# A change to a kernel

A Trainium2 kernel in Tile. Each change is traced through the code before it is run; then its result is given, and at the end why.

## The inputs

The reference program's inputs, by name, type and shape:

~~~text
x: float32 [16, 64, 64, 128]
L0_conv_wf0: float32 [128, 128]
L0_conv_uf0: float32 [128, 128]
L0_conv_bf0: float32 [128]
L0_conv_wf1: float32 [128, 128]
L0_conv_uf1: float32 [128, 128]
L0_conv_bf1: float32 [128]
L0_conv_wi: float32 [128, 128]
L0_conv_ui: float32 [128, 128]
L0_conv_bi: float32 [128]
L0_conv_wo: float32 [128, 128]
L0_conv_uo: float32 [128, 128]
L0_conv_bo: float32 [128]
L0_conv_wc: float32 [128, 128]
L0_conv_uc: float32 [128, 128]
L0_conv_bc: float32 [128]
L1_conv_in_w: float32 [512, 128]
L1_conv_conv_w: float32 [256, 4]
L1_conv_conv_b: float32 [256]
L1_conv_x_w: float32 [40, 256]
L1_conv_dt_w: float32 [256, 8]
L1_conv_dt_b: float32 [256]
L1_conv_A_log: float32 [256, 16]
L1_conv_D: float32 [256]
L1_conv_out_w: float32 [128, 256]
~~~

## The kernel

This version passes the check below.

~~~python
from contextlib import ExitStack
import concourse.bass as bass
import concourse.tile as tile
from concourse import mybir
from concourse._compat import with_exitstack
from concourse.masks import make_identity
F32 = mybir.dt.float32
AF = mybir.ActivationFunctionType
ALU = mybir.AluOpType
PSUM = bass.MemoryType.PSUM
DRAM = bass.MemoryType.DRAM
P = 128
B, HH, WW, C = 16, 64, 64, 128
L = HH * WW
GROUP = 4
GN_EPS = 1e-5
DI, NS, RANK, TAPS = 256, 16, 8, 4
NH = DI // P
NDBL = RANK + 2 * NS
T = 512
NCH = L // T
PAD = TAPS - 1
NB = T // P
HB = B // 2
GI = P // HB
def bc(ap, axis, n):
    ap = ap.unsqueeze(axis)
    shape = list(ap.shape)
    shape[axis] = n
    return ap.to_broadcast(shape)
@with_exitstack
def conv_preact_kernel(ctx: ExitStack, tc: tile.TileContext, a: dict):
    nc = tc.nc
    x, out = a["x"], a["out"]
    const = ctx.enter_context(tc.tile_pool(name="const", bufs=1))
    dram = ctx.enter_context(tc.tile_pool(name="dram", bufs=1, space=DRAM))
    x1 = dram.tile([B * L, C], F32, name="x1")
    ident = const.tile([P, P], F32, name="ident")
    make_identity(nc, ident)
    eps = const.tile([P, 1], F32, name="eps")
    nc.vector.memset(eps, GN_EPS)
    gavg = const.tile([P, P // GROUP, GROUP], F32, name="gavg")
    gsum = const.tile([P, P // GROUP], F32, name="gsum")
    nc.vector.tensor_reduce(
        gsum, ident.rearrange("p (g k) -> p g k", k=GROUP), mybir.AxisListType.X, ALU.add
    )
    nc.vector.tensor_scalar_mul(gavg, bc(gsum, 2, GROUP), 1.0 / GROUP)
    gavg = gavg.rearrange("p g k -> p (g k)")
    def group_norm(pool, psum, mv, n, tag):
        pm = psum.tile([P, n], F32, name=f"pm_{tag}", tag="misc")
        nc.tensor.matmul(pm, lhsT=gavg, rhs=mv[:, :, 0], start=True, stop=True)
        mean = pool.tile([P, n], F32, name=f"mean_{tag}", tag="gn_mean")
        nc.vector.tensor_copy(mean, pm)
        dev = pool.tile([P, n], F32, name=f"dev_{tag}", tag="gn_dev")
        nc.vector.tensor_sub(dev, mv[:, :, 0], mean)
        sq = pool.tile([P, n], F32, name=f"sq_{tag}", tag="gn_sq")
        nc.vector.tensor_mul(sq, dev, dev)
        nc.vector.tensor_add(sq, sq, mv[:, :, 1])
        pv = psum.tile([P, n], F32, name=f"pv_{tag}", tag="misc")
        nc.tensor.matmul(pv, lhsT=gavg, rhs=sq, start=True, stop=True)
        std = pool.tile([P, n], F32, name=f"std_{tag}", tag="gn_std")
        nc.scalar.activation(std, pv, AF.Sqrt, bias=eps)
        scale = pool.tile([P, n], F32, name=f"scale_{tag}", tag="gn_scale")
        nc.vector.reciprocal(scale, std)
        shift = pool.tile([P, n], F32, name=f"shift_{tag}", tag="gn_shift")
        nc.vector.scalar_tensor_tensor(shift, mean, -1.0, scale, ALU.mult, ALU.mult)
        return scale, shift
    layer0(tc, a, const, ident, group_norm, x, x1)
    layer1(tc, a, const, ident, group_norm, x1, out)
def layer0(tc, a, const, ident, group_norm, x, x1):
    nc = tc.nc
    gates = ["f0", "f1", "i", "o", "c"]
    with ExitStack() as ctx:
        wp = ctx.enter_context(tc.tile_pool(name="l0w", bufs=1))
        xp = ctx.enter_context(tc.tile_pool(name="l0x", bufs=8))
        gp = ctx.enter_context(tc.tile_pool(name="l0g", bufs=2))
        psum = ctx.enter_context(tc.tile_pool(name="l0p", bufs=3, space=PSUM))
        SB = 8
        mv = wp.tile([P, B, 2], F32, name="mv")
        for b in range(B):
            stats = gp.tile([P, NCH, 6], F32, name=f"stats_{b}", tag="stats")
            xb = x[b].rearrange("h w c -> (h w) c").rearrange("(p n) c -> p n c", p=P)
            for q in range(L // P // SB):
                xs = xp.tile([P, SB, C], F32, name=f"xs_{b}_{q}", tag="xs", bufs=4)
                nc.sync.dma_start(xs, xb[:, q * SB : (q + 1) * SB, :])
                for g in range(SB // NB):
                    pt = psum.tile([P, T], F32, name=f"ps_{b}_{q}_{g}", tag="misc")
                    for j in range(NB):
                        nc.tensor.transpose(pt[:, j * P : (j + 1) * P], xs[:, g * NB + j, :], ident)
                    nc.vector.bn_stats(stats[:, q * (SB // NB) + g, :], pt)
            nc.vector.bn_aggr(mv[:, b, :], stats.rearrange("p n s -> p (n s)"))
        w_sb = wp.tile([P, 5, C], F32, name="w_sb")
        u_sb = wp.tile([P, 5, C], F32, name="u_sb")
        b_sb = wp.tile([P, 5], F32, name="b_sb")
        for n, g in enumerate(gates):
            nc.scalar.dma_start(w_sb[:, n, :], a[f"L0_conv_w{g}"])
            nc.scalar.dma_start(u_sb[:, n, :], a[f"L0_conv_u{g}"])
            nc.scalar.dma_start(b_sb[:, n : n + 1], a[f"L0_conv_b{g}"].unsqueeze(1))
        scale, shift = group_norm(wp, psum, mv, B, "l0")
        state = {}
        for w in range(2):
            for s in "hc":
                for par in range(2):
                    t = wp.tile([P, HH + 1, HB], F32, name=f"{s}_{w}_{par}")
                    nc.vector.memset(t, 0.0)
                    state[s, w, par] = t
        def rows_of(t, w, k, i, m):
            return bass.AP(
                t.tensor,
                t.offset + w * HB * L * C + i * (WW - 1) * C + k * C,
                [[(WW - 1) * C, m], [L * C, HB], [1, C]],
            )
        def blocks_of(n):
            return [(g, min(GI, n - g * GI)) for g in range(-(-n // GI))]
        def load(k, w):
            lo, hi = max(0, k - (WW - 1)), min(HH - 1, k)
            n = hi - lo + 1
            nm = f"{k}_{w}"
            xl = xp.tile([P, T // P, C], F32, name=f"xl_{nm}", tag="xl")
            for g, m in blocks_of(n):
                nc.sync.dma_start(xl[: m * HB, g, :], rows_of(x, w, k, lo + g * GI, m))
            pt = psum.tile([P, T], F32, name=f"pt_{nm}", tag="misc")
            for g, m in blocks_of(n):
                r = m * HB
                nc.tensor.transpose(pt[:, g * P : g * P + r], xl[:r, g, :], ident[:r, :r])
            xn = gp.tile([P, HH, HB], F32, name=f"xn_{nm}", tag="xn", bufs=3)
            xv = xn[:, :n, :]
            nc.vector.tensor_mul(
                xv,
                pt[:, : n * HB].rearrange("p (i b) -> p i b", b=HB),
                bc(scale[:, w * HB : (w + 1) * HB], 1, n),
            )
            nc.vector.tensor_add(xv, xv, bc(shift[:, w * HB : (w + 1) * HB], 1, n))
            return k, w, lo, n, nm, xl, xv
        def cell(loaded):
            k, w, lo, n, nm, _, xv = loaded
            cols = n * HB
            hp, cp = state["h", w, (k + 1) % 2], state["c", w, (k + 1) % 2]
            hn, cn = state["h", w, k % 2], state["c", w, k % 2]
            up, left = slice(lo, lo + n), slice(lo + 1, lo + 1 + n)
            hs = gp.tile([P, HH, HB], F32, name=f"hs_{nm}", tag="hs")
            nc.vector.tensor_add(hs[:, :n, :], hp[:, up, :], hp[:, left, :])
            rec = [hp[:, up, :], hp[:, left, :]] + [hs[:, :n, :]] * 3
            act = []
            for gi, g in enumerate(gates):
                pg = psum.tile([P, T], F32, name=f"pg_{g}_{nm}", tag="gate", bufs=5)
                pgv = pg[:, :cols]
                nc.tensor.matmul(pgv, lhsT=w_sb[:, gi, :], rhs=xv, start=True, stop=False)
                nc.tensor.matmul(pgv, lhsT=u_sb[:, gi, :], rhs=rec[gi], start=False, stop=True)
                ag = gp.tile([P, HH, HB], F32, name=f"a_{g}_{nm}", tag=f"a_{g}")
                agv = ag[:, :n, :]
                nc.scalar.activation(
                    agv.rearrange("p i b -> p (i b)"),
                    pgv,
                    AF.Tanh if g == "c" else AF.Sigmoid,
                    bias=b_sb[:, gi : gi + 1],
                )
                act.append(agv)
            f0, f1, it, ot, cand = act
            nc.gpsimd.tensor_mul(f0, f0, cp[:, up, :])
            nc.vector.tensor_mul(f1, f1, cp[:, left, :])
            nc.vector.tensor_mul(it, it, cand)
            nc.vector.tensor_add(f0, f0, f1)
            nc.vector.tensor_add(cn[:, left, :], f0, it)
            nc.scalar.activation(cand, cn[:, left, :], AF.Tanh)
            nc.vector.tensor_mul(hn[:, left, :], ot, cand)
        def store(loaded):
            k, w, lo, n, nm, xl, _ = loaded
            hv = state["h", w, k % 2][:, lo + 1 : lo + 1 + n, :].rearrange("p i b -> p (i b)")
            ph = psum.tile([P, T // P, C], F32, name=f"ph_{nm}", tag="misc")
            for g, m in blocks_of(n):
                r = m * HB
                nc.tensor.transpose(ph[:r, g, :], hv[:, g * P : g * P + r], ident)
            full = n // GI
            if full:
                nc.vector.tensor_add(xl[:, :full, :], ph[:, :full, :], xl[:, :full, :])
            if n % GI:
                r = (n % GI) * HB
                nc.vector.tensor_add(xl[:r, full, :], ph[:r, full, :], xl[:r, full, :])
            for g, m in blocks_of(n):
                nc.scalar.dma_start(rows_of(x1, w, k, lo + g * GI, m), xl[: m * HB, g, :])
        steps = [(k, w) for k in range(HH + WW - 1) for w in range(2)]
        before, now = None, load(*steps[0])
        for n in range(len(steps)):
            after = load(*steps[n + 1]) if n + 1 < len(steps) else None
            cell(now)
            if before:
                store(before)
            before, now = now, after
        store(before)
def layer1(tc, a, const, ident, group_norm, x1, out):
    nc = tc.nc
    with ExitStack() as ctx:
        wp = ctx.enter_context(tc.tile_pool(name="l1w", bufs=1))
        xp = ctx.enter_context(tc.tile_pool(name="l1x", bufs=2))
        gp = ctx.enter_context(tc.tile_pool(name="l1g", bufs=2))
        cp = ctx.enter_context(tc.tile_pool(name="l1c", bufs=2))
        vp = ctx.enter_context(tc.tile_pool(name="l1v", bufs=1))
        sp = ctx.enter_context(tc.tile_pool(name="l1s", bufs=2))
        psum = ctx.enter_context(tc.tile_pool(name="l1p", bufs=2, space=PSUM))
        def halves(name, n):
            t = wp.tile([P, NH, n], F32, name=f"{name}_sb")
            src = a[f"L1_conv_{name}"]
            if len(src.shape) == 1:
                src = src.unsqueeze(1)
            nc.scalar.dma_start(t, src.rearrange("(h p) n -> p h n", p=P))
            return t
        in_wT = wp.tile([P, 2 * DI], F32, name="in_wT")
        nc.scalar.dma_start(in_wT, a["L1_conv_in_wT"])
        dt_wT = wp.tile([RANK, DI], F32, name="dt_wT")
        nc.scalar.dma_start(dt_wT, a["L1_conv_dt_wT"])
        x_wT = halves("x_wT", NDBL)
        out_wT = halves("out_wT", C)
        conv_w, conv_b = halves("conv_w", TAPS), halves("conv_b", 1)
        dt_b, dvec = halves("dt_b", 1), halves("D", 1)
        amat = halves("A_log", NS)
        nc.scalar.activation(amat, amat, AF.Exp)
        nc.vector.tensor_scalar_mul(amat, amat, -1.0)
        sel = wp.tile([NDBL, 2 * NS, P], F32, name="sel")
        nc.vector.tensor_copy(sel, bc(ident[:NDBL, RANK:NDBL], 2, P))
        xT = vp.tile([P, L], F32, name="xT")
        xpre = vp.tile([P, NH, L + 2 * PAD], F32, name="xpre")
        zs = vp.tile([P, NH, L], F32, name="zs")
        yf = vp.tile([P, NH, L], F32, name="yf")
        nc.vector.memset(xpre[:, :, :PAD], 0.0)
        nc.vector.memset(xpre[:, :, PAD + L :], 0.0)
        carry = wp.tile([P, 2, NH, NS], F32, name="carry")
        def tokens(t, b, c):
            r = b * L + c * T
            return t[r : r + T, :].rearrange("(j p) c -> p j c", p=P)
        def order(b):
            both = [[(0, c) for c in range(NCH)], [(1, c) for c in reversed(range(NCH))]]
            return both[b % 2] + both[1 - b % 2]
        norm = {}
        def read(b, c):
            if b not in norm:
                norm[b] = gp.tile([P, NCH, 6], F32, name=f"st_{b}", tag="stats")
            xl = xp.tile([P, NB, C], F32, name=f"xl_{b}_{c}", tag="xl")
            nc.sync.dma_start(xl, tokens(x1, b, c))
            pt = psum.tile([P, T], F32, name=f"pt_{b}_{c}", tag="misc")
            for j in range(NB):
                nc.tensor.transpose(pt[:, j * P : (j + 1) * P], xl[:, j, :], ident)
            nc.scalar.copy(xT[:, c * T : (c + 1) * T], pt)
            nc.vector.bn_stats(norm[b][:, c, :], xT[:, c * T : (c + 1) * T])
        def normal(b):
            mv = gp.tile([P, 1, 2], F32, name=f"mv_{b}", tag="mv")
            nc.vector.bn_aggr(mv[:, 0, :], norm[b].rearrange("p n s -> p (n s)"))
            norm[b] = group_norm(gp, psum, mv, 1, f"l1_{b}")
        def project(b, c):
            scale, shift = norm[b]
            sl = slice(c * T, (c + 1) * T)
            nc.vector.tensor_scalar(xT[:, sl], xT[:, sl], scale, shift, ALU.mult, ALU.add)
            for m in range(2 * NH):
                pp = psum.tile([P, T], F32, name=f"pp_{b}_{c}_{m}", tag="misc")
                nc.tensor.matmul(
                    pp, lhsT=in_wT[:, m * P : (m + 1) * P], rhs=xT[:, sl], start=True, stop=True
                )
                if m < NH:
                    nc.scalar.copy(xpre[:, m, PAD + c * T : PAD + (c + 1) * T], pp)
                else:
                    nc.scalar.activation(zs[:, m - NH, sl], pp, AF.Silu)
        def prepare(b, d, c, tiles):
            nm = f"{b}_{d}_{c}"
            xc = cp.tile([P, NH, T], F32, name=f"xc_{nm}", tag="xc")
            dbl = cp.tile([NDBL, T], F32, name=f"dbl_{nm}", tag="dbl")
            dt = cp.tile([P, NH, T], F32, name=f"dt_{nm}", tag="dt")
            dtx = cp.tile([P, NH, T], F32, name=f"dtx_{nm}", tag="dtx")
            tiles.update(xc=xc, dbl=dbl, dt=dt, dtx=dtx)
            acc = sp.tile([P, NH, T], F32, name=f"acc_{nm}", tag="acc", bufs=1)
            tap = sp.tile([P, NH, T], F32, name=f"tap_{nm}", tag="tap", bufs=1)
            for k in range(TAPS):
                t0 = c * T + (k if d == 0 else 2 * PAD - k)
                for h in range(NH):
                    nc.gpsimd.tensor_scalar(
                        (acc if k == 0 else tap)[:, h, :],
                        xpre[:, h, t0 : t0 + T],
                        conv_w[:, h, k : k + 1],
                        conv_b[:, h, :] if k == 0 else 0.0,
                        ALU.mult,
                        ALU.add,
                    )
                if k:
                    nc.gpsimd.tensor_add(acc, acc, tap)
                yield
            yield
            nc.scalar.activation(xc, acc, AF.Silu)
            yield
            pd = psum.tile([NDBL, T], F32, name=f"pd_{nm}", tag="misc")
            for h in range(NH):
                nc.tensor.matmul(
                    pd, lhsT=x_wT[:, h, :], rhs=xc[:, h, :], start=(h == 0), stop=(h == NH - 1)
                )
            nc.scalar.copy(dbl, pd)
            yield
            e = sp.tile([P, NH, T], F32, name=f"e_{nm}", tag="acc", bufs=1)
            u = sp.tile([P, NH, T], F32, name=f"u_{nm}", tag="tap", bufs=1)
            for h in range(NH):
                pv = psum.tile([P, T], F32, name=f"pv_{nm}_{h}", tag="misc")
                nc.tensor.matmul(
                    pv, lhsT=dt_wT[:, h * P : (h + 1) * P], rhs=dbl[:RANK, :], start=True, stop=True
                )
                nc.scalar.activation(e[:, h, :], pv, AF.Abs, bias=dt_b[:, h, :])
                nc.vector.tensor_scalar(dt[:, h, :], pv, dt_b[:, h, :], 0.0, ALU.add, ALU.max)
            yield
            nc.scalar.activation(e, e, AF.Exp, scale=-1.0)
            nc.gpsimd.tensor_scalar(u, e, 1.0, 1.0, ALU.mult, ALU.add)
            yield
            nc.scalar.activation(dtx, u, AF.Ln)
            nc.gpsimd.tensor_scalar(u, u, 1.0, -1.0, ALU.mult, ALU.add)
            nc.gpsimd.tensor_sub(e, e, u)
            yield
            nc.gpsimd.tensor_add(e, e, dtx)
            nc.gpsimd.tensor_add(dt, dt, e)
            yield
            yield
            yield
            nc.vector.tensor_mul(dtx, dt, xc)
            yield
            for h in range(NH):
                nc.gpsimd.tensor_scalar(
                    xc[:, h, :], xc[:, h, :], dvec[:, h, :], 0.0, ALU.mult, ALU.add
                )
        def scan(b, n, tiles, aside):
            d, c = order(b)[n]
            first, second = n % NCH == 0, n >= NCH
            nm = f"{b}_{d}_{c}"
            rev = slice(None, None, -1 if d else 1)
            last = 0 if d else T - 1
            py = [
                psum.tile([P, T], F32, name=f"py_{nm}_{h}", tag=f"py{h}", bufs=1) for h in range(NH)
            ]
            def rows(s):
                both = []
                for k, t in enumerate(("pb", "pc")):
                    pt = psum.tile([P, T], F32, name=f"{t}_{nm}_{s}", tag=t)
                    nc.tensor.matmul(
                        pt, lhsT=sel[:, k * NS + s, :], rhs=tiles["dbl"], start=True, stop=True
                    )
                    both.append(bc(pt, 1, NH))
                return both
            ahead = rows(0)
            for s in range(NS):
                brow, crow = ahead
                da = sp.tile([P, NH, T], F32, name=f"da_{nm}_{s}", tag="da")
                for h in range(NH):
                    nc.scalar.activation(
                        da[:, h, :], tiles["dt"][:, h, :], AF.Exp, scale=amat[:, h, s : s + 1]
                    )
                dbx = sp.tile([P, NH, T], F32, name=f"dbx_{nm}_{s}", tag="dbx", bufs=3)
                nc.vector.tensor_mul(dbx, tiles["dtx"], brow)
                hst = sp.tile([P, NH, T], F32, name=f"hst_{nm}_{s}", tag="hst")
                for h in range(NH):
                    nc.vector.tensor_tensor_scan(
                        hst[:, h, rev],
                        da[:, h, rev],
                        dbx[:, h, rev],
                        0.0 if first else carry[:, d, h, s : s + 1],
                        ALU.mult,
                        ALU.add,
                    )
                nc.gpsimd.tensor_copy(carry[:, d, :, s : s + 1], hst[:, :, last : last + 1])
                if s + 1 < NS:
                    ahead = rows(s + 1)
                nc.vector.tensor_mul(dbx, hst, crow)
                for h in range(NH):
                    nc.tensor.matmul(
                        py[h], lhsT=ident, rhs=dbx[:, h, :], start=(s == 0), stop=(s == NS - 1)
                    )
                aside(s)
            sl = slice(c * T, (c + 1) * T)
            y = yf[:, :, sl]
            for h in range(NH):
                if second:
                    nc.vector.tensor_add(y[:, h, :], y[:, h, :], py[h])
                else:
                    nc.scalar.copy(y[:, h, :], py[h])
            nc.gpsimd.tensor_add(y, y, tiles["xc"])
            if not second:
                return
            nc.gpsimd.tensor_mul(y, y, zs[:, :, sl])
            xr = xp.tile([P, NB, C], F32, name=f"xr_{nm}", tag="xr")
            nc.sync.dma_start(xr, tokens(x1, b, c))
            po = psum.tile([P, NB, C], F32, name=f"po_{nm}", tag="misc")
            for j in range(NB):
                for h in range(NH):
                    nc.tensor.matmul(
                        po[:, j, :],
                        lhsT=y[:, h, j * P : (j + 1) * P],
                        rhs=out_wT[:, h, :],
                        start=(h == 0),
                        stop=(h == NH - 1),
                    )
            nc.vector.tensor_add(xr, xr, po)
            nc.sync.dma_start(tokens(out, b, c), xr)
        def project_aside(b, n):
            if n == 0 and b > 0:
                project(b, order(b - 1)[-1][1])
            elif n > NCH and b + 1 < B:
                project(b + 1, order(b)[n - 1][1])
        def read_aside(b, n):
            if b + 1 < B:
                if 0 < n <= NCH:
                    read(b + 1, n - 1)
                if n == NCH:
                    normal(b + 1)
        for c in range(NCH):
            read(0, c)
        normal(0)
        for c in range(NCH):
            project(0, c)
        tiles = {}
        for _ in prepare(0, *order(0)[0], tiles):
            pass
        for b in range(B):
            for n in range(2 * NCH):
                following = {}
                parts = iter(())
                if (b, n) != (B - 1, 2 * NCH - 1):
                    nb, nn = (b, n + 1) if n + 1 < 2 * NCH else (b + 1, 0)
                    parts = prepare(nb, *order(nb)[nn], following)
                def aside(s):
                    if s == 1:
                        read_aside(b, n)
                    if s == 5:
                        project_aside(b, n)
                    next(parts, None)
                scan(b, n, tiles, aside)
                for _ in parts:
                    pass
                tiles = following
_TRANSPOSED = ["in_w", "x_w", "dt_w", "out_w"]
_SHAPE = (B, HH, WW, C)
def kernel(**inputs):
    import numpy as _np
    import concourse.bacc as _bacc
    from concourse.bass_utils import run_bass_kernel_spmd as _run
    nc = _bacc.Bacc("TRN2", target_bir_lowering=False, num_devices=1)
    arrays, args = {}, {}
    for name, v in inputs.items():
        v = _np.asarray(v)
        if name.removeprefix("L1_conv_") in _TRANSPOSED:
            name, v = name + "T", v.T
        v = _np.ascontiguousarray(v)
        arrays[f"in_{name}_dram"] = v
        args[name] = nc.dram_tensor(
            f"in_{name}_dram", v.shape, mybir.dt.from_np(v.dtype), kind="ExternalInput"
        ).ap()
    got = nc.dram_tensor("out_0_dram", (B * L, C), F32, kind="ExternalOutput").ap()
    args["out"] = got
    with tile.TileContext(nc) as tc:
        conv_preact_kernel(tc, args)
    r = _run(nc, [arrays], core_ids=[0])
    return r.results[0]["out_0_dram"].reshape(_SHAPE)
~~~

## The check

Each version is built for the chip and then run in the instruction-level simulator with its race detector on. The run must end, and the outputs must be finite and agree with the reference within bounds. A version can fail by a data race, a semaphore race, a deadlock, NaN or inf, wrong values, a read of memory that it has not written, or a refusal by the build. The simulator fills memory that was never written with NaN and refuses most reads of bytes that still belong to an earlier tile. Tile gives a tile its slot at its first write; tiles of one tag take their slots in the order in which the code first writes them, while other ready work may be reordered; a deadlock over slots is found when the kernel is built.

## Change 1, to the kernel above

~~~diff
--- before.py
+++ after.py
@@ -197,7 +197,8 @@
         cp = ctx.enter_context(tc.tile_pool(name="l1c", bufs=2))
         vp = ctx.enter_context(tc.tile_pool(name="l1v", bufs=1))
         sp = ctx.enter_context(tc.tile_pool(name="l1s", bufs=2))
-        psum = ctx.enter_context(tc.tile_pool(name="l1p", bufs=2, space=PSUM))
+        dp = ctx.enter_context(tc.tile_pool(name="l1d", bufs=3, space=DRAM))
+        psum = ctx.enter_context(tc.tile_pool(name="l1p", bufs=1, space=PSUM))
         def halves(name, n):
             t = wp.tile([P, NH, n], F32, name=f"{name}_sb")
             src = a[f"L1_conv_{name}"]
@@ -211,223 +212,376 @@
         nc.scalar.dma_start(dt_wT, a["L1_conv_dt_wT"])
         x_wT = halves("x_wT", NDBL)
         out_wT = halves("out_wT", C)
-        conv_w, conv_b = halves("conv_w", TAPS), halves("conv_b", 1)
+        conv_b = halves("conv_b", 1)
         dt_b, dvec = halves("dt_b", 1), halves("D", 1)
         amat = halves("A_log", NS)
         nc.scalar.activation(amat, amat, AF.Exp)
         nc.vector.tensor_scalar_mul(amat, amat, -1.0)
-        sel = wp.tile([NDBL, 2 * NS, P], F32, name="sel")
-        nc.vector.tensor_copy(sel, bc(ident[:NDBL, RANK:NDBL], 2, P))
-        xT = vp.tile([P, L], F32, name="xT")
-        xpre = vp.tile([P, NH, L + 2 * PAD], F32, name="xpre")
-        zs = vp.tile([P, NH, L], F32, name="zs")
+        wk = wp.tile([P, TAPS, DI], F32, name="wk")
+        cw = sp.tile([P, NH, T], F32, name="cw", tag="hst", bufs=3)
+        cwv = cw.rearrange("p h t -> p (h t)")[:, : DI * TAPS]
+        cw_src = a["L1_conv_conv_w"]
+        nc.scalar.dma_start(cwv, bass.AP(cw_src.tensor, cw_src.offset, [[0, P], [1, DI * TAPS]]))
+        for k in range(TAPS):
+            nc.vector.tensor_mul(
+                wk[:, k, :], in_wT[:, :DI], cwv.rearrange("p (d k) -> p k d", k=TAPS)[:, k, :]
+            )
+        sel = wp.tile([NDBL, NS, P], F32, name="sel")
+        nc.vector.tensor_copy(sel, bc(ident[:NDBL, RANK + NS : NDBL], 2, P))
+        xT = []
+        for i in range(2):
+            t = vp.tile([P, L + 2 * PAD], F32, name=f"xT{i}")
+            nc.vector.memset(t[:, :PAD], 0.0)
+            nc.vector.memset(t[:, PAD + L :], 0.0)
+            xT.append(t)
         yf = vp.tile([P, NH, L], F32, name="yf")
-        nc.vector.memset(xpre[:, :, :PAD], 0.0)
-        nc.vector.memset(xpre[:, :, PAD + L :], 0.0)
         carry = wp.tile([P, 2, NH, NS], F32, name="carry")
         def tokens(t, b, c):
             r = b * L + c * T
             return t[r : r + T, :].rearrange("(j p) c -> p j c", p=P)
-        def order(b):
-            both = [[(0, c) for c in range(NCH)], [(1, c) for c in reversed(range(NCH))]]
-            return both[b % 2] + both[1 - b % 2]
+        order = [(0, c) for c in range(NCH)] + [(1, c) for c in reversed(range(NCH))]
+        NP = len(order)
+        CG = 4
+        POOL_C = (1, 4, 7, 9, 11, 13)
+        def misc(name):
+            return psum.tile([P, T], F32, name=name, tag="misc")
         norm = {}
-        def read(b, c):
+        raw = {}
+        def read_load(b, c):
+            xl = xp.tile([P, NB, C], F32, name=f"xl_{b}_{c}", tag="xl")
+            nc.sync.dma_start(xl, tokens(x1, b, c))
+            raw[b, c] = xl
+        def read_turn(b, c):
             if b not in norm:
                 norm[b] = gp.tile([P, NCH, 6], F32, name=f"st_{b}", tag="stats")
-            xl = xp.tile([P, NB, C], F32, name=f"xl_{b}_{c}", tag="xl")
-            nc.sync.dma_start(xl, tokens(x1, b, c))
-            pt = psum.tile([P, T], F32, name=f"pt_{b}_{c}", tag="misc")
+            xl = raw.pop((b, c))
+            pt = misc(f"pt_{b}_{c}")
             for j in range(NB):
                 nc.tensor.transpose(pt[:, j * P : (j + 1) * P], xl[:, j, :], ident)
-            nc.scalar.copy(xT[:, c * T : (c + 1) * T], pt)
-            nc.vector.bn_stats(norm[b][:, c, :], xT[:, c * T : (c + 1) * T])
+            dst = xT[b % 2][:, PAD + c * T : PAD + (c + 1) * T]
+            nc.scalar.copy(dst, pt)
+            nc.vector.bn_stats(norm[b][:, c, :], dst)
         def normal(b):
             mv = gp.tile([P, 1, 2], F32, name=f"mv_{b}", tag="mv")
             nc.vector.bn_aggr(mv[:, 0, :], norm[b].rearrange("p n s -> p (n s)"))
             norm[b] = group_norm(gp, psum, mv, 1, f"l1_{b}")
-        def project(b, c):
+        def normalise(b, c):
             scale, shift = norm[b]
-            sl = slice(c * T, (c + 1) * T)
-            nc.vector.tensor_scalar(xT[:, sl], xT[:, sl], scale, shift, ALU.mult, ALU.add)
-            for m in range(2 * NH):
-                pp = psum.tile([P, T], F32, name=f"pp_{b}_{c}_{m}", tag="misc")
+            dst = xT[b % 2][:, PAD + c * T : PAD + (c + 1) * T]
+            nc.scalar.activation(dst, dst, AF.Identity, bias=shift, scale=scale)
+        class Pass:
+            def __init__(self, b, n):
+                self.b, self.n = b, n
+                self.d, self.c = order[n]
+                self.second = n >= NCH
+                self.first = n % NCH == 0
+                self.nm = f"{b}_{n}"
+                self.rev = slice(None, None, -1 if self.d else 1)
+                self.last = 0 if self.d else T - 1
+                self.brow, self.crow, self.h, self.hc, self.da, self.dbx = {}, {}, {}, {}, {}, {}
+                self.pc = {}
+                self.summed = 0
+                self.py = None
+            def conv(self, h):
+                if h == 0:
+                    self.xc = cp.tile([P, NH, T], F32, name=f"xc_{self.nm}", tag="xc")
+                pp = misc(f"pp_{self.nm}_{h}")
+                for k in range(TAPS):
+                    t0 = self.c * T + (k if self.d == 0 else 2 * PAD - k)
+                    nc.tensor.matmul(
+                        pp,
+                        lhsT=wk[:, k, h * P : (h + 1) * P],
+                        rhs=xT[self.b % 2][:, t0 : t0 + T],
+                        start=(k == 0),
+                        stop=(k == TAPS - 1),
+                    )
+                nc.scalar.activation(self.xc[:, h, :], pp, AF.Identity, bias=conv_b[:, h, :])
+            def gate(self, h):
+                if not self.second:
+                    return
+                if h == 0:
+                    self.z = cp.tile([P, NH, T], F32, name=f"z_{self.nm}", tag="z")
+                pp = misc(f"pz_{self.nm}_{h}")
+                t0 = PAD + self.c * T
                 nc.tensor.matmul(
-                    pp, lhsT=in_wT[:, m * P : (m + 1) * P], rhs=xT[:, sl], start=True, stop=True
+                    pp,
+                    lhsT=in_wT[:, (NH + h) * P : (NH + h + 1) * P],
+                    rhs=xT[self.b % 2][:, t0 : t0 + T],
+                    start=True,
+                    stop=True,
                 )
-                if m < NH:
-                    nc.scalar.copy(xpre[:, m, PAD + c * T : PAD + (c + 1) * T], pp)
+                nc.scalar.copy(self.z[:, h, :], pp)
+            def silu(self):
+                nc.scalar.activation(self.xc, self.xc, AF.Silu)
+                if self.second:
+                    nc.scalar.activation(self.z, self.z, AF.Silu)
+            def xproj(self):
+                pd = psum.tile([NDBL, T], F32, name=f"pd_{self.nm}", tag="misc")
+                for h in range(NH):
+                    nc.tensor.matmul(
+                        pd,
+                        lhsT=x_wT[:, h, :],
+                        rhs=self.xc[:, h, :],
+                        start=(h == 0),
+                        stop=(h == NH - 1),
+                    )
+                self.dbl = cp.tile([NDBL, T], F32, name=f"dbl_{self.nm}", tag="dbl")
+                nc.scalar.copy(self.dbl, pd)
+                self.dram = dp.tile([2 * NS, T], F32, name=f"rows_{self.nm}", tag="rows")
+                nc.sync.dma_start(self.dram, self.dbl[RANK:NDBL, :])
+            def spread(self, row, n):
+                src = bass.AP(
+                    self.dram.tensor, self.dram.offset + row * T, [[0, P], [T, n], [1, T]]
+                )
+                if row < NS:
+                    t = sp.tile([P, n, T], F32, name=f"br_{self.nm}_{row}", tag="br", bufs=3)
+                    for i in range(n):
+                        self.brow[row + i] = t[:, i, :]
                 else:
-                    nc.scalar.activation(zs[:, m - NH, sl], pp, AF.Silu)
-        def prepare(b, d, c, tiles):
-            nm = f"{b}_{d}_{c}"
-            xc = cp.tile([P, NH, T], F32, name=f"xc_{nm}", tag="xc")
-            dbl = cp.tile([NDBL, T], F32, name=f"dbl_{nm}", tag="dbl")
-            dt = cp.tile([P, NH, T], F32, name=f"dt_{nm}", tag="dt")
-            dtx = cp.tile([P, NH, T], F32, name=f"dtx_{nm}", tag="dtx")
-            tiles.update(xc=xc, dbl=dbl, dt=dt, dtx=dtx)
-            acc = sp.tile([P, NH, T], F32, name=f"acc_{nm}", tag="acc", bufs=1)
-            tap = sp.tile([P, NH, T], F32, name=f"tap_{nm}", tag="tap", bufs=1)
-            for k in range(TAPS):
-                t0 = c * T + (k if d == 0 else 2 * PAD - k)
+                    t = sp.tile([P, n, T], F32, name=f"cr_{self.nm}_{row}", tag="cr", bufs=3)
+                    for i in range(n):
+                        self.crow[row - NS + i] = t[:, i, :]
+                nc.sync.dma_start(t, src)
+            def dtproj(self, h):
+                if h == 0:
+                    self.dt = cp.tile([P, NH, T], F32, name=f"dt_{self.nm}", tag="dt")
+                pv = misc(f"pv_{self.nm}_{h}")
+                nc.tensor.matmul(
+                    pv,
+                    lhsT=dt_wT[:, h * P : (h + 1) * P],
+                    rhs=self.dbl[:RANK, :],
+                    start=True,
+                    stop=True,
+                )
+                nc.scalar.activation(self.dt[:, h, :], pv, AF.Identity, bias=dt_b[:, h, :])
+            def softplus(self):
+                nc.scalar.activation(self.dt, self.dt, AF.Softplus)
+            def times(self, h):
+                if h == 0:
+                    self.dtx = cp.tile([P, NH, T], F32, name=f"dtx_{self.nm}", tag="dtx")
+                pv = misc(f"pt_{self.nm}_{h}")
+                nc.scalar.copy(pv, self.dt[:, h, :])
+                nc.vector.tensor_mul(self.dtx[:, h, :], pv, self.xc[:, h, :])
+            def decay(self, s):
                 for h in range(NH):
-                    nc.gpsimd.tensor_scalar(
-                        (acc if k == 0 else tap)[:, h, :],
-                        xpre[:, h, t0 : t0 + T],
-                        conv_w[:, h, k : k + 1],
-                        conv_b[:, h, :] if k == 0 else 0.0,
+                    t = psum.tile([P, T], F32, name=f"da_{self.nm}_{s}_{h}", tag="da", bufs=3)
+                    nc.scalar.activation(
+                        t, self.dt[:, h, :], AF.Exp, scale=amat[:, h, s : s + 1]
+                    )
+                    self.da[s, h] = t
+            def drive(self, s):
+                t = sp.tile([P, NH, T], F32, name=f"dbx_{self.nm}_{s}", tag="dbx", bufs=3)
+                nc.gpsimd.tensor_mul(t, self.dtx, bc(self.brow.pop(s), 1, NH))
+                self.dbx[s] = t
+            def scan(self, s):
+                t = sp.tile([P, NH, T], F32, name=f"hst_{self.nm}_{s}", tag="hst", bufs=3)
+                dbx = self.dbx.pop(s)
+                for h in range(NH):
+                    nc.vector.tensor_tensor_scan(
+                        t[:, h, self.rev],
+                        self.da.pop((s, h))[:, self.rev],
+                        dbx[:, h, self.rev],
+                        0.0 if self.first else carry[:, self.d, h, s : s + 1],
                         ALU.mult,
                         ALU.add,
                     )
-                if k:
-                    nc.gpsimd.tensor_add(acc, acc, tap)
-                yield
-            yield
-            nc.scalar.activation(xc, acc, AF.Silu)
-            yield
-            pd = psum.tile([NDBL, T], F32, name=f"pd_{nm}", tag="misc")
-            for h in range(NH):
-                nc.tensor.matmul(
-                    pd, lhsT=x_wT[:, h, :], rhs=xc[:, h, :], start=(h == 0), stop=(h == NH - 1)
+                self.h[s] = t
+            def keep(self, s):
+                nc.scalar.copy(
+                    carry[:, self.d, :, s : s + 1], self.h[s][:, :, self.last : self.last + 1]
                 )
-            nc.scalar.copy(dbl, pd)
-            yield
-            e = sp.tile([P, NH, T], F32, name=f"e_{nm}", tag="acc", bufs=1)
-            u = sp.tile([P, NH, T], F32, name=f"u_{nm}", tag="tap", bufs=1)
-            for h in range(NH):
-                pv = psum.tile([P, T], F32, name=f"pv_{nm}_{h}", tag="misc")
-                nc.tensor.matmul(
-                    pv, lhsT=dt_wT[:, h * P : (h + 1) * P], rhs=dbl[:RANK, :], start=True, stop=True
-                )
-                nc.scalar.activation(e[:, h, :], pv, AF.Abs, bias=dt_b[:, h, :])
-                nc.vector.tensor_scalar(dt[:, h, :], pv, dt_b[:, h, :], 0.0, ALU.add, ALU.max)
-            yield
-            nc.scalar.activation(e, e, AF.Exp, scale=-1.0)
-            nc.gpsimd.tensor_scalar(u, e, 1.0, 1.0, ALU.mult, ALU.add)
-            yield
-            nc.scalar.activation(dtx, u, AF.Ln)
-            nc.gpsimd.tensor_scalar(u, u, 1.0, -1.0, ALU.mult, ALU.add)
-            nc.gpsimd.tensor_sub(e, e, u)
-            yield
-            nc.gpsimd.tensor_add(e, e, dtx)
-            nc.gpsimd.tensor_add(dt, dt, e)
-            yield
-            yield
-            yield
-            nc.vector.tensor_mul(dtx, dt, xc)
-            yield
-            for h in range(NH):
-                nc.gpsimd.tensor_scalar(
-                    xc[:, h, :], xc[:, h, :], dvec[:, h, :], 0.0, ALU.mult, ALU.add
-                )
-        def scan(b, n, tiles, aside):
-            d, c = order(b)[n]
-            first, second = n % NCH == 0, n >= NCH
-            nm = f"{b}_{d}_{c}"
-            rev = slice(None, None, -1 if d else 1)
-            last = 0 if d else T - 1
-            py = [
-                psum.tile([P, T], F32, name=f"py_{nm}_{h}", tag=f"py{h}", bufs=1) for h in range(NH)
-            ]
-            def rows(s):
-                both = []
-                for k, t in enumerate(("pb", "pc")):
-                    pt = psum.tile([P, T], F32, name=f"{t}_{nm}_{s}", tag=t)
+            def crow_psum(self, s):
+                if s in POOL_C:
+                    return
+                t = psum.tile([P, T], F32, name=f"pc_{self.nm}_{s}", tag="pc", bufs=2)
+                nc.tensor.matmul(t, lhsT=sel[:, s, :], rhs=self.dbl, start=True, stop=True)
+                self.pc[s] = t
+            def out_of(self, s):
+                t = sp.tile([P, NH, T], F32, name=f"hc_{self.nm}_{s}", tag="hc", bufs=3)
+                if s in POOL_C:
+                    nc.gpsimd.tensor_mul(t, self.h.pop(s), bc(self.crow.pop(s), 1, NH))
+                else:
+                    nc.vector.tensor_mul(t, self.h.pop(s), bc(self.pc.pop(s), 1, NH))
+                self.hc[s] = t
+            def sums(self, s):
+                sl = slice(self.c * T, (self.c + 1) * T)
+                if self.py is None:
+                    self.py = [
+                        psum.tile([P, T], F32, name=f"py_{self.nm}_{h}", tag=f"py{h}")
+                        for h in range(NH)
+                    ]
+                    if self.second:
+                        for h in range(NH):
+                            nc.tensor.matmul(
+                                self.py[h], lhsT=ident, rhs=yf[:, h, sl], start=True, stop=False
+                            )
+                hc = self.hc.pop(s)
+                for h in range(NH):
                     nc.tensor.matmul(
-                        pt, lhsT=sel[:, k * NS + s, :], rhs=tiles["dbl"], start=True, stop=True
-                    )
-                    both.append(bc(pt, 1, NH))
-                return both
-            ahead = rows(0)
-            for s in range(NS):
-                brow, crow = ahead
-                da = sp.tile([P, NH, T], F32, name=f"da_{nm}_{s}", tag="da")
+                        self.py[h],
+                        lhsT=ident,
+                        rhs=hc[:, h, :],
+                        start=(self.summed == 0 and not self.second),
+                        stop=(self.summed == NS - 1),
+                    )
+                self.summed += 1
+            def finish(self):
+                sl = slice(self.c * T, (self.c + 1) * T)
+                if self.second:
+                    self.y = cp.tile([P, NH, T], F32, name=f"y_{self.nm}", tag="y", bufs=1)
                 for h in range(NH):
-                    nc.scalar.activation(
-                        da[:, h, :], tiles["dt"][:, h, :], AF.Exp, scale=amat[:, h, s : s + 1]
-                    )
-                dbx = sp.tile([P, NH, T], F32, name=f"dbx_{nm}_{s}", tag="dbx", bufs=3)
-                nc.vector.tensor_mul(dbx, tiles["dtx"], brow)
-                hst = sp.tile([P, NH, T], F32, name=f"hst_{nm}_{s}", tag="hst")
-                for h in range(NH):
-                    nc.vector.tensor_tensor_scan(
-                        hst[:, h, rev],
-                        da[:, h, rev],
-                        dbx[:, h, rev],
-                        0.0 if first else carry[:, d, h, s : s + 1],
+                    py = self.py[h]
+                    nc.vector.scalar_tensor_tensor(
+                        py if self.second else yf[:, h, sl],
+                        self.xc[:, h, :],
+                        dvec[:, h, :],
+                        py,
                         ALU.mult,
                         ALU.add,
                     )
-                nc.gpsimd.tensor_copy(carry[:, d, :, s : s + 1], hst[:, :, last : last + 1])
-                if s + 1 < NS:
-                    ahead = rows(s + 1)
-                nc.vector.tensor_mul(dbx, hst, crow)
+                    if self.second:
+                        nc.vector.tensor_mul(self.y[:, h, :], py, self.z[:, h, :])
+            def residual(self):
+                self.xr = xp.tile([P, NB, C], F32, name=f"xr_{self.nm}", tag="xr")
+                nc.sync.dma_start(self.xr, tokens(x1, self.b, self.c))
+            def project(self):
+                po = misc(f"po_{self.nm}")
                 for h in range(NH):
                     nc.tensor.matmul(
-                        py[h], lhsT=ident, rhs=dbx[:, h, :], start=(s == 0), stop=(s == NS - 1)
-                    )
-                aside(s)
-            sl = slice(c * T, (c + 1) * T)
-            y = yf[:, :, sl]
-            for h in range(NH):
-                if second:
-                    nc.vector.tensor_add(y[:, h, :], y[:, h, :], py[h])
-                else:
-                    nc.scalar.copy(y[:, h, :], py[h])
-            nc.gpsimd.tensor_add(y, y, tiles["xc"])
-            if not second:
-                return
-            nc.gpsimd.tensor_mul(y, y, zs[:, :, sl])
-            xr = xp.tile([P, NB, C], F32, name=f"xr_{nm}", tag="xr")
-            nc.sync.dma_start(xr, tokens(x1, b, c))
-            po = psum.tile([P, NB, C], F32, name=f"po_{nm}", tag="misc")
-            for j in range(NB):
-                for h in range(NH):
-                    nc.tensor.matmul(
-                        po[:, j, :],
-                        lhsT=y[:, h, j * P : (j + 1) * P],
-                        rhs=out_wT[:, h, :],
+                        po,
+                        lhsT=out_wT[:, h, :],
+                        rhs=self.y[:, h, :],
                         start=(h == 0),
                         stop=(h == NH - 1),
                     )
-            nc.vector.tensor_add(xr, xr, po)
-            nc.sync.dma_start(tokens(out, b, c), xr)
-        def project_aside(b, n):
-            if n == 0 and b > 0:
-                project(b, order(b - 1)[-1][1])
-            elif n > NCH and b + 1 < B:
-                project(b + 1, order(b)[n - 1][1])
-        def read_aside(b, n):
-            if b + 1 < B:
-                if 0 < n <= NCH:
-                    read(b + 1, n - 1)
-                if n == NCH:
-                    normal(b + 1)
-        for c in range(NCH):
-            read(0, c)
-        normal(0)
-        for c in range(NCH):
-            project(0, c)
-        tiles = {}
-        for _ in prepare(0, *order(0)[0], tiles):
-            pass
-        for b in range(B):
-            for n in range(2 * NCH):
-                following = {}
-                parts = iter(())
-                if (b, n) != (B - 1, 2 * NCH - 1):
-                    nb, nn = (b, n + 1) if n + 1 < 2 * NCH else (b + 1, 0)
-                    parts = prepare(nb, *order(nb)[nn], following)
-                def aside(s):
-                    if s == 1:
-                        read_aside(b, n)
-                    if s == 5:
-                        project_aside(b, n)
-                    next(parts, None)
-                scan(b, n, tiles, aside)
-                for _ in parts:
-                    pass
-                tiles = following
+                self.o = cp.tile([P, T], F32, name=f"o_{self.nm}", tag="o", bufs=1)
+                nc.scalar.copy(self.o, po)
+            def store(self):
+                po = misc(f"pr_{self.nm}")
+                for j in range(NB):
+                    nc.tensor.transpose(
+                        po[:, j * P : (j + 1) * P], self.o[:, j * P : (j + 1) * P], ident
+                    )
+                nc.vector.tensor_add(
+                    self.xr, self.xr, po.rearrange("p (j c) -> p j c", c=C)
+                )
+                nc.sync.dma_start(tokens(out, self.b, self.c), self.xr)
+        passes = [Pass(b, n) for b in range(B) for n in range(NP)]
+        units = [(p, s) for p in range(len(passes)) for s in range(NS)]
+        def slot(p, s):
+            cur = passes[p] if p >= 0 else None
+            nxt = passes[p + 1] if p + 1 < len(passes) else None
+            prv = passes[p - 1] if p > 0 else None
+            if nxt:
+                if s == 2:
+                    nxt.conv(0)
+                elif s == 4:
+                    nxt.conv(1)
+                elif s == 5:
+                    nxt.gate(0)
+                elif s == 6:
+                    nxt.gate(1)
+                    nxt.silu()
+                elif s == 7:
+                    nxt.xproj()
+                elif s == 8:
+                    nxt.dtproj(0)
+                elif s == 9:
+                    nxt.dtproj(1)
+                    nxt.softplus()
+                elif s == 11:
+                    nxt.times(0)
+                elif s == 12:
+                    nxt.times(1)
+            if prv and prv.second:
+                if s == 3:
+                    prv.residual()
+                elif s == 7:
+                    prv.project()
+                elif s == 10:
+                    prv.store()
+            if cur:
+                b, n = cur.b, cur.n
+                if b + 1 < B:
+                    if n < NCH:
+                        if s == 1:
+                            read_load(b + 1, n)
+                        if s == 13:
+                            read_turn(b + 1, n)
+                    else:
+                        if n == NCH and s == 1:
+                            normal(b + 1)
+                        if s == 3:
+                            normalise(b + 1, n - NCH)
+        def spreads(p, s):
+            if not 0 <= p < len(passes):
+                return
+            q = passes[p]
+            if s in (-7, -6, 2, 6):
+                q.spread({-7: 0, -6: CG, 2: 2 * CG, 6: 3 * CG}[s], CG)
+            for i, r in enumerate(POOL_C):
+                if s == r - 5:
+                    q.spread(NS + r, 1)
+        with tc.manual_schedule():
+            for c in range(NCH):
+                read_load(0, c)
+                read_turn(0, c)
+            normal(0)
+            for c in range(NCH):
+                normalise(0, c)
+            for s in range(NS):
+                slot(-1, s)
+                spreads(0, s - NS)
+            first = passes[0]
+            first.drive(0)
+            first.drive(1)
+            first.decay(0)
+            def at(u):
+                return (passes[units[u][0]], units[u][1]) if 0 <= u < len(units) else (None, 0)
+            waiting = []
+            for u in range(len(units) + 4):
+                q, s = at(u)
+                q1, s1 = at(u - 1)
+                if q:
+                    q.crow_psum(s)
+                if q1:
+                    q1.keep(s1)
+                qn, sn = at(u + 1)
+                if qn:
+                    qn.decay(sn)
+                if q1 and s1 in POOL_C:
+                    q1.out_of(s1)
+                qd, sd = at(u + 2)
+                if q:
+                    q.scan(s)
+                if q1 and s1 not in POOL_C:
+                    q1.out_of(s1)
+                if qd:
+                    qd.drive(sd)
+                if q1:
+                    lag = 2 if s1 in POOL_C else 1
+                    if s1 == 0:
+                        lag = 3
+                    waiting.append((max(u + lag, waiting[-1][0] if waiting else 0), q1, s1))
+                while waiting and waiting[0][0] <= u:
+                    _, qy, sy = waiting.pop(0)
+                    qy.sums(sy)
+                    if qy.summed == NS:
+                        qy.finish()
+                if q:
+                    p = units[u][0]
+                    slot(p, s)
+                    spreads(p, s)
+                    spreads(p + 1, s - NS)
+            while waiting:
+                _, qy, sy = waiting.pop(0)
+                qy.sums(sy)
+                if qy.summed == NS:
+                    qy.finish()
+            end = passes[-1]
+            end.residual()
+            end.project()
+            end.store()
 _TRANSPOSED = ["in_w", "x_w", "dt_w", "out_w"]
 _SHAPE = (B, HH, WW, C)
 def kernel(**inputs):
~~~

### Trace

1. The hunks, in order.
- Pools: `psum` drops to `bufs=1`, and a DRAM pool `dp` (`bufs=3`) appears.
- Weights: `conv_w` is folded into `wk` through `cw` (tag `hst`). `sel` keeps only the 16 C rows. Two padded `xT` tiles replace `xT`, `xpre` and `zs`.
- Order: forward chunks come first, then reverse, in every batch. `read`/`project` become `read_load`, `read_turn` and `normalise`.
- `Pass`: B rows go through DRAM into `br`, and six C rows into `cr`. `da` moves to PSUM (3 banks), `pc` takes 2, `py0`/`py1` take 1 each. Softplus is one activation.
- Driver: `tc.manual_schedule()` with `slot`, `spreads` and the `waiting` list.

2. Does PSUM fit? misc 1 + da 3 + pc 2 + py0 1 + py1 1 = 8 banks, each tile at most 2 KiB. The Trainium skill's PSUM page gives 8 banks, so it fits exactly.

3. Does SBUF fit? Bytes per partition:
- const 512+32+512+128 = 1184.
- wp 2048+1024+320+1024+96+128+4096+8192+256 = 17184.
- vp 2·16416+32768 = 65600.
- xp 8192, gp about 768.
- cp: xc, dt, dtx, z at 8192 each, plus dbl 4096, y 4096, o 2048 = 43008.
- sp: hst, dbx, hc at 12288 each, br 3·8192 = 24576, cr 6144 = 67584.

The total is 203520, below about 208 KiB.

4. Is the folded convolution the same function? `wk[c,k,d] = in_wT[c,d]*conv_w[d,k]`: `cwv` reads 1024 contiguous elements as (d k), and `cw` holds 2·512 = 1024. The old `xpre` padding was zero and the input projection has no bias, so zero pads in `xT` are equivalent; `normalise` touches only the interior. The reverse window's largest end is 7·512+6+512 = 4102, the width of `xT`. `conv_b` enters by the Identity bias, then Silu. It agrees.

5. Are the rows right? `dbl` rows 8..23 are B and 24..39 are C. `self.dbl[RANK:NDBL, :]` puts B at DRAM rows 0..15 and C at 16..31. `spread(NS + r, 1)` fills `crow[r]`, and `sel` starts at `RANK + NS`. The first write of `rows` is `xproj` at s=7; the first spread is at s-16=-7, so s=9. The dependency is on the same DRAM tensor. Pass p's rows are last read at its s=8. Closed.

6. Does `br` rotate safely? Groups load at s=9, 10 of the preceding pass, then at 2 and 6. The group at 6 takes the slot of rows 0..3, driven at units -2..1. The next g0 at 9 takes rows 4..7, driven at 2..5. The next g1 at 10 takes rows 8..11, driven at 6..9. Next, g2 at 2 takes rows 12..15, driven at 10..13. For `cr`, row 13 loads at s=8 in row 7's slot, whose `out_of(7)` is emitted earlier in unit 8. Row 9 at s=4 follows `out_of(1)` at unit 2. All releases precede.

7. Does `da` with three slots lock up? In unit u, `qn.decay(sn)` precedes `q.scan(s)` in the text. With da(u,0), da(u,1) live, da(u+1,0) takes the third slot and da(u+1,1) must await `scan(u)` half 0, emitted later. ScalarE waits, VectorE does not: `scan(u)` needs da(u), dbx(u) from GpSimd two units earlier, and a carry kept about a pass earlier. VectorE's older work needs only ScalarE work from earlier units. No engine cycle results, provided the schedule keeps order per engine and not across engines. The body of `manual_schedule` is not printed.

8. Does `hc` lock up? Due units: s=0 at 1+3=4, s=1 at 2+2=4, s=2 at 4, s=3 at 5. At unit 4 `out_of(3)` on VectorE wants a fourth slot while 0, 1 and 2 await `sums`, printed later. TensorE has no work before `sums(0)` that needs `out_of(3)`: unit 4 skips `crow_psum` since 4 is in `POOL_C`, and unit 2's `conv(0)` only needed misc. `py` was released by the previous `finish` at s=1 (s=15 is due at 17). `scan(4)` precedes `out_of(3)`, so ScalarE's wait of step 7 clears too. Acyclic. At the pass end, 13 and 14 are due at 16 and 15 at 17, at most three live.

9. Do other rotations hold? `pc`: rows 14, 15, then 0 of the next pass; 14 is read in unit 15 and row 0 is written in unit 16. `xc` of p+2 is first written at s=2 of p+1, after `finish` of p at s=1. `y` is written at s=1, read by `project` at s=7, rewritten a pass later. `dbx` and `hst` need at most three. misc, one bank, is always drained by ScalarE or VectorE work printed before its next use, `times` included.

10. Is the batch turnover right? `read_turn(b+1, n)` fills the other `xT` during n=0..7, whose last readers finished in pass 14 of batch b-1. `normal(b+1)` is at n=8, s=1, after chunk 7 at n=7, s=13. Chunk 0 is normalised at n=8, before `conv(0)` of the next batch at n=15, s=2. `yf` chunk 7 is written by pass 7's `finish` at s=1 of pass 8 and read by the seeding matmul at s=4. Good.

11. Are accumulation and operands legal? Second passes start with ident × yf, `start=True`; later matmuls use `start=False`, each `py` in its own bank. The skill allows one PSUM tensor input per VectorE instruction: the scan has `da`, `out_of` has `pc`, `finish` has `py`, `times` has `pv`. GpSimd operands are all SBUF. ScalarE's fp32 writes to PSUM are allowed.

12. Is Softplus sound? `dt_b` is added first, then softplus, the same function the old Abs/Exp/Ln form spelled out. The Trainium skill's function list ends in an ellipsis and does not say whether Softplus is built; this stays a residual doubt.

13. Does the tail finish? The last row is due at unit len+1, inside `range(len(units) + 4)`; the last pass's projection and store follow, and the previous pass's output is stored in the last pass.

14. Weighing: no fault is certain. The riskiest new access is the write of da(u+1,1) into the slot read by a later-printed `scan(u)`; it closes because `nc.vector.tensor_tensor_scan` there waits on nothing ScalarE issues after that write. The remaining doubts are a stricter ordering in `manual_schedule` (D) and support for Softplus (H). The forecast is a pass.

Verdict before the run: it passes the check (chance of passing: 74 in 100).

### Result

The version passed the check. It also gave the right result on a Trainium2 chip.

## Why change 1 passed

A near version deadlocked:

~~~text
DeadlockException: Deadlock detected!
Tile dbx_0_8_9_17080 (needed by I-17081, InstTensorTensor from kernel.py::374) is waiting for a slot of tag 'dbx' of pool 'l1s' (bufs=3); all of that tag's slots are held by dbx_0_8_6_17013, dbx_0_8_7_17043, dbx_0_8_8_17064.
Tile z_0_9_17025 (needed by I-17028, InstTensorCopy from kernel.py::313) is waiting for a slot of tag 'z' of pool 'l1c' (bufs=1); all of that tag's slots are held by z_0_8_16684.
Tile pz_0_9_1_17047 (needed by I-17048, InstMatmult from kernel.py::306) is waiting for a slot of tag 'misc' of pool 'l1p' (bufs=1); all of that tag's slots are held by pz_0_9_0_17026.
[cut]
~~~

From that version to this one:

~~~diff
--- before.py
+++ after.py
@@ -301,5 +301,5 @@
                     return
                 if h == 0:
-                    self.z = cp.tile([P, NH, T], F32, name=f"z_{self.nm}", tag="z", bufs=1)
+                    self.z = cp.tile([P, NH, T], F32, name=f"z_{self.nm}", tag="z")
                 pp = misc(f"pz_{self.nm}_{h}")
                 t0 = PAD + self.c * T
@@ -474,11 +474,11 @@
             prv = passes[p - 1] if p > 0 else None
             if nxt:
-                if s == 0:
+                if s == 2:
                     nxt.conv(0)
-                elif s == 2:
+                elif s == 4:
                     nxt.conv(1)
-                elif s == 4:
+                elif s == 5:
                     nxt.gate(0)
-                elif s == 5:
+                elif s == 6:
                     nxt.gate(1)
                     nxt.silu()
@@ -495,7 +495,7 @@
                     nxt.times(1)
             if prv and prv.second:
-                if s == 4:
+                if s == 3:
                     prv.residual()
-                elif s == 6:
+                elif s == 7:
                     prv.project()
                 elif s == 10:
~~~

The weakest place is the rotation of `z` across second passes. `gate(0)` of pass p+1 is printed at s=5 of pass p, but `finish` of pass p, which last reads `self.z`, is printed at s=1 of pass p+1. Two `z` tiles therefore overlap. `self.z = cp.tile(..., tag="z")` inherits `bufs=2`, so pass 9 takes a free slot. Pass 10 writes at s=5 of pass 9, after pass 8's `finish` at s=1.

With `bufs=1`, `z_0_9` waits for `z_0_8`, as the message prints. By the code, the waiting `nc.scalar.copy(self.z[:, h, :], pp)` was issued at s=4 of pass 8. `tc.manual_schedule()` keeps ScalarE's instructions in written order, so the later `decay(6)` likely stands behind it. Then `scan(6)` lacks its `da`, `dbx_0_8_6` stays held, and `dbx_0_8_9` waits. `pz_0_9_0` keeps the one `misc` bank, so `pz_0_9_1` waits. `finish` of pass 8 lies beyond all this.

The rule comes from the code and message: a slot count must cover tiles whose lifetimes overlap in issue order when the release that a waiting write needs depends on work behind that write. Moving `gate` alone from s=4 to s=5 would leave it before that `finish` (not run).

The trace in hindsight. The forecast was right. Steps 7 and 8 decided it, by closing the `da` and `hc` waits. Step 9 claims "Do other rotations hold?" but never tests `z`, the tag that deadlocked nearby; step 3 only counts its bytes.

One number is false: step 3, "gp about 768". Padded to 32 bytes, the tags take 192 + 7·32 = 416, doubled 832; the total becomes 203584, still below about 208 KiB.

Step 7 rested on the unprinted body of `manual_schedule`. The result settles that doubt for this build, and step 12's doubt about Softplus, on the chip too.

To carry over. When a pass prepares the next one early, compare where each tag's next tile is first written with where the previous tile is last read. Do it for every tag, including those used only in some passes.
